# A change to a kernel

A Trainium2 kernel in Tile for eight cores. Each change is traced through the code before it is run; then its result is given, and at the end why.

## The inputs

From the reference program:

~~~python
kernel_name = 'mk_seq_postln_d1_jaxref_r8_83b021'
~~~

The reference program's inputs, by name, type and shape, before any split over the cores:

~~~text
L0_attn_embeddings: bfloat16 [8, 512, 128]
L0_attn_W_Q: bfloat16 [128, 128]
L0_attn_W_K: bfloat16 [128, 128]
L0_attn_W_V: bfloat16 [128, 128]
L0_ffn_gate_w: bfloat16 [128, 8]
L0_ffn_gate_b: bfloat16 [8]
L0_ffn_w1: bfloat16 [8, 128, 512]
L0_ffn_b1: bfloat16 [8, 512]
L0_ffn_w2: bfloat16 [8, 512, 128]
L0_ffn_b2: bfloat16 [8, 128]
L0_ffn_ln_g: bfloat16 [128]
L0_ffn_ln_b: bfloat16 [128]
~~~

## The kernel

This version passes the check below.

~~~python
import concourse.bass as bass
import concourse.tile as tile
from concourse import mybir
from concourse.libnrt import (
    PhysicalAddress,
    get_dma_mask_from_physical,
    logical_to_physical_core_id,
)
F32 = mybir.dt.float32
BF16 = mybir.dt.bfloat16
ALU = mybir.AluOpType
ACT = mybir.ActivationFunctionType
AX = mybir.AxisListType
ET = mybir.EngineType
NEG = -1.0e30
EPS = 1e-5
TEMP = 0.9
def input_shard_spec():
    return {"L0_attn_embeddings": (("core_a", "core_b", "hbm"), None, None)}
def _bcast(ap, parts):
    a = ap.unsqueeze(0)
    return a.broadcast_to([parts, *a.shape[1:]])
def kernel(tc, ins, outs):
    nc = tc.nc
    V, S, T, G = nc.vector, nc.scalar, nc.tensor, nc.gpsimd
    emb = ins["L0_attn_embeddings"]
    out = outs[0]
    scale = 1.0 / float(128.0) ** 0.5
    with (
        tc.sbuf_pool(name="const", bufs=1) as cp,
        tc.sbuf_pool(name="work", bufs=4) as wk,
        tc.sbuf_pool(name="hid", bufs=3) as hp,
        tc.psum_pool(name="ps", bufs=1) as ps,
    ):
        uid = [0]
        def bank(n):
            uid[0] += 1
            return ps.tile([128, 512], F32, name=f"b{uid[0]}", offset=2048 * n)
        def bankh(n):
            uid[0] += 1
            return ps.tile([128, 1024], BF16, name=f"b{uid[0]}", offset=2048 * n)
        def big(n):
            uid[0] += 1
            return ps.tile([128, 2, 512], F32, name=f"b{uid[0]}", offset=4096 * n)
        x_sb = cp.tile([128, 4, 128], BF16, name="x_sb")
        wq = cp.tile([128, 128], BF16, name="wq")
        wk_ = cp.tile([128, 128], BF16, name="wk")
        wva = cp.tile([128, 144], BF16, name="wva")
        gw = cp.tile([128, 8], BF16, name="gw")
        gb = cp.tile([1, 8], BF16, name="gb")
        w1 = cp.tile([128, 8, 512], BF16, name="w1")
        w1p = cp.tile([128, 8, 512], BF16, name="w1p")
        w2 = cp.tile([128, 8, 4, 128], BF16, name="w2")
        b2 = cp.tile([16, 2, 128], BF16, name="b2")
        lng = cp.tile([128, 128], BF16, name="lng")
        lnb = cp.tile([128, 128], BF16, name="lnb")
        w1d = ins["L0_ffn_w1"]
        w2d = ins["L0_ffn_w2"]
        def load_w1(es):
            nc.sync.dma_start(out=w1[:, es], in_=w1d[es].rearrange("e d f -> d e f"))
        def load_w2(es):
            nc.sync.dma_start(out=w2[:, es], in_=w2d[es].rearrange("e (p q) d -> p e q d", q=4))
        V.memset(b2[:], 0.0)
        nc.sync.dma_start(out=x_sb[:], in_=emb[0].rearrange("(c p) d -> p c d", p=128))
        nc.sync.dma_start(out=wq[:], in_=ins["L0_attn_W_Q"][:, :])
        nc.sync.dma_start(out=wk_[:], in_=ins["L0_attn_W_K"][:, :])
        nc.sync.dma_start(out=wva[:, 0:128], in_=ins["L0_attn_W_V"][:, :])
        nc.sync.dma_start(out=gw[:], in_=ins["L0_ffn_gate_w"][:, :])
        load_w1(slice(0, 2))
        nc.sync.dma_start(out=gb[:], in_=ins["L0_ffn_gate_b"][:].unsqueeze(0))
        row = cp.tile([128, 4, 512], BF16, name="row")
        for es in (slice(2, 4), slice(4, 6)):
            nc.sync.dma_start(out=row[:, es.start - 2:es.stop - 2], in_=_bcast(w1d[es, 127, :], 128))
            load_w1(es)
        load_w1(slice(6, 8))
        nc.sync.dma_start(out=w1p[127:128].rearrange("o e f -> o (e f)"),
                          in_=ins["L0_ffn_b1"][:, :].rearrange("e f -> (e f)").unsqueeze(0))
        load_w2(slice(0, 2))
        load_w2(slice(2, 4))
        load_w2(slice(4, 8))
        for k in range(2):
            nc.sync.dma_start(out=b2[8 * k:8 * k + 8, k], in_=ins["L0_ffn_b2"][:, :])
        nc.sync.dma_start(out=lnb[:], in_=_bcast(ins["L0_ffn_ln_b"][:], 128))
        nc.sync.dma_start(out=lng[:], in_=_bcast(ins["L0_ffn_ln_g"][:], 128))
        gath = [cp.tile([128, 7, 128], BF16, name=f"gath{c}") for c in range(4)]
        groups = [list(range(8))]
        with (
            tc.collective(replica_groups=groups, shared_outs=[g[:] for g in gath], sems=4) as cc,
            tc.manual_schedule(engines={ET.PE, ET.Activation, ET.DVE, ET.Pool}),
        ):
            recv = cc.sems
            negones = cp.tile([128, 128], BF16, name="negones")
            V.memset(negones[:], -1.0)
            ident = cp.tile([128, 128], BF16, name="ident")
            V.memset(ident[:], 0.0)
            dummy = cp.tile([128, 1], F32, name="dummy")
            V.memset(dummy[:], 0.0)
            S.activation(dummy[:], dummy[:], ACT.Exp)
            G.affine_select(out=ident[:], in_=ident[:], compare_op=ALU.not_equal, fill=1.0,
                            base=0, pattern=[[-1, 128]], channel_multiplier=1)
            wide = negones[:].unsqueeze(1).broadcast_to([128, 2, 128])
            wt = bank(7)
            def warm(k):
                for _ in range(k):
                    T.matmul(wt[:, 0:256].rearrange("p (a b) -> p a b", b=128), negones[:], wide)
            warm(10)
            maskq = cp.tile([128, 128], BF16, name="maskq")
            V.memset(maskq[:], 0.0)
            G.affine_select(out=maskq[:], in_=maskq[:], compare_op=ALU.is_ge, fill=NEG,
                            base=0, pattern=[[-1, 128]], channel_multiplier=1)
            maskk = cp.tile([128, 128], BF16, name="maskk")
            V.memset(maskk[:], 0.0)
            G.affine_select(out=maskk[:], in_=maskk[:], compare_op=ALU.is_ge, fill=NEG,
                            base=0, pattern=[[1, 128]], channel_multiplier=-1)
            a0 = cp.tile([128, 128], BF16, name="a0")
            G.affine_select(out=a0[:], in_=ident[:], compare_op=ALU.not_equal, fill=-1.0,
                            base=-127, pattern=[[0, 128]], channel_multiplier=1)
            ones = cp.tile([128, 128], BF16, name="ones")
            V.memset(ones[:], 1.0)
            mhalf = cp.tile([128, 1], F32, name="mhalf")
            V.memset(mhalf[:], -0.5)
            va = cp.tile([128, 4, 137], BF16, name="va")
            V.memset(va[:, :, 136:137], 1.0)
            x1b = cp.tile([128, 4, 128], BF16, name="x1b")
            V.memset(x1b[:, :, 127:128], 1.0)
            tieb = cp.tile([128, 8], F32, name="tieb")
            for e in range(8):
                V.memset(tieb[:, e:e + 1], -1e-6 * e)
            xt = cp.tile([128, 512], BF16, name="xt")
            qt = cp.tile([128, 512], BF16, name="qt")
            kt = cp.tile([128, 512], BF16, name="kt")
            for a in range(2):
                xt_ps = bankh(a)
                hs = slice(a * 256, a * 256 + 256)
                for b in range(2):
                    T.transpose(xt_ps[:, b * 128:(b + 1) * 128], x_sb[:, 2 * a + b, :], ident[:])
                (V.tensor_copy if a == 0 else S.copy)(xt[:, hs], xt_ps[:, 0:256])
            warm(2)
            for a in range(2):
                hs = slice(a * 256, a * 256 + 256)
                q_ps = bank(2 + 2 * a)
                T.matmul(q_ps[:, 0:256], wq[:], xt[:, hs])
                S.copy(qt[:, hs], q_ps[:, 0:256])
                k_ps = bank(3 + 2 * a)
                T.matmul(k_ps[:, 0:256], wk_[:], xt[:, hs])
                V.tensor_copy(kt[:, hs], k_ps[:, 0:256])
            xe = cp.tile([128, 4, 136], F32, name="xe")
            G.tensor_copy(xe[:, :, 0:128], x_sb[:])
            sp = [None] * 4
            m = [wk.tile([128, 1], F32, name="m") for _ in range(4)]
            dg = [wk.tile([128, 128], BF16, name="dg") for _ in range(4)]
            pt = [wk.tile([128, 512], BF16, name="pt") for _ in range(4)]
            def qi(i):
                return qt[:, i * 128:(i + 1) * 128]
            def s_mm(i):
                n = (i + 1) * 128
                T.matmul(sp[i][0], qi(i), kt[:, 0:n], start=True, stop=False)
                T.matmul(sp[i][0][:, n - 128:n], ident[:], maskq[:], start=False, stop=True)
            def s_max(i):
                V.reduce_max(m[i][:], sp[i][0], axis=AX.X)
                V.tensor_scalar(dg[i][:], ident[:], m[i][:], None, ALU.mult)
            def st_mm(i):
                st = sp[i][1]
                for j in range(i + 1):
                    sj = st[:, j * 128:(j + 1) * 128]
                    T.matmul(sj, kt[:, j * 128:(j + 1) * 128], qi(i), start=True, stop=False)
                    if j == i:
                        T.matmul(sj, ident[:], maskk[:], start=False, stop=False)
                    T.matmul(sj, negones[:], dg[i][:], start=False, stop=True)
            def exps(i):
                S.activation(pt[i][:, 0:(i + 1) * 128], sp[i][1], ACT.Exp, scale=scale)
            def prep(e, wp):
                T.matmul(wp, a0[:], w1[:, e, :])
            def prep_out(e, wp):
                S.copy(w1p[0:127, e, :], wp[0:127])
            w1q = w1p[:].rearrange("d e (p q) -> d e q p", q=4)
            def s_bank(n, i):
                return bank(n)[:, 0:(i + 1) * 128]
            def prep1(e, n):
                wp = bank(n)
                prep(e, wp[:])
                prep_out(e, wp[:])
            wvt_ps = bankh(6)
            T.transpose(wvt_ps[:, 0:128], wva[:, 0:128], ident[:])
            wvt = cp.tile([128, 128], BF16, name="wvt")
            S.copy(wvt[:], wvt_ps[:, 0:128])
            G.tensor_copy(wva[:, 136:144], gw[:])
            sp[0] = (s_bank(0, 0), s_bank(4, 0))
            sp[1] = (s_bank(1, 1), s_bank(5, 1))
            s_mm(0)
            s_max(0)
            s_mm(1)
            s_max(1)
            sm_ps = bank(6)
            T.matmul(sm_ps[:, 0:8], wvt[:], gw[:])
            T.matmul(sm_ps[:, 8:16], ones[:], gw[:])
            T.matmul(sm_ps[:, 16:24], ones[0:1, :], gb[:])
            S.copy(wva[:, 128:136], sm_ps[:, 0:8])
            csgb = cp.tile([128, 16], F32, name="csgb")
            S.copy(csgb[:], sm_ps[:, 8:24])
            G.tensor_tensor(csgb[:, 8:16], csgb[:, 8:16], tieb[:], ALU.add)
            def sub(e):
                G.tensor_tensor(w1p[0:127, e, :], w1[0:127, e, :], row[0:127, e - 2, :], ALU.subtract)
            for e in range(2, 5):
                sub(e)
            prep1(0, 3)
            sp[2] = (s_bank(2, 2), s_bank(0, 2))
            s_mm(2)
            s_max(2)
            st_mm(0)
            exps(0)
            sp[3] = (s_bank(3, 3), s_bank(1, 3))
            s_mm(3)
            def vproj(a):
                v_ps = bank(6 + a)
                for b in range(2):
                    c = 2 * a + b
                    T.matmul(v_ps[:, b * 144:b * 144 + 144], xt[:, c * 128:(c + 1) * 128], wva[:])
                v3 = v_ps[:, 0:288].rearrange("p (b n) -> p b n", b=2)
                S.copy(va[:, 2 * a:2 * a + 2, 0:136], v3[:, :, 0:136])
                S.copy(xe[:, 2 * a:2 * a + 2, 128:136], v3[:, :, 136:144])
            vproj(0)
            st_mm(1)
            exps(1)
            y = cp.tile([128, 4, 136], F32, name="y")
            mv = cp.tile([128, 4, 2], F32, name="mv")
            rstd = cp.tile([128, 4], F32, name="rstd")
            x1T = cp.tile([128, 4, 128], BF16, name="x1T")
            logit = cp.tile([128, 4, 8], F32, name="logit")
            m8 = cp.tile([128, 4, 8], F32, name="m8")
            p = cp.tile([128, 4, 8], F32, name="p")
            acc = cp.tile([128, 4, 128], F32, name="acc")
            xb = cp.tile([128, 4, 128], F32, name="xb")
            op = [None] * 4
            def pv(i, n):
                op[i] = bank(n)
                for j in range(i + 1):
                    T.matmul(op[i][:, 0:137], pt[i][:, j * 128:(j + 1) * 128], va[:, j, :],
                             start=(j == 0), stop=(j == i))
            def ln1(i):
                V.scalar_tensor_tensor(y[:, i, :], xe[:, i, :], op[i][:, 136:137], op[i][:, 0:136],
                                       ALU.mult, ALU.add)
                er2 = wk.tile([128, 1], F32, name="er2")
                V.tensor_scalar(er2[:], op[i][:, 136:137], EPS, op[i][:, 136:137], ALU.mult, ALU.mult)
                yield
                bs = wk.tile([128, 6], F32, name="bs")
                V.bn_stats(bs[:], y[:, i, 0:128])
                yield
                V.bn_aggr(mv[:, i, :], bs[:])
                yield
                ve = wk.tile([128, 1], F32, name="ve")
                V.tensor_scalar(ve[:], mv[:, i, 1:2], er2[:], None, ALU.add)
                G.tensor_tensor(rstd[:, i:i + 1], ve[:], mhalf[:], ALU.pow)
                yield
                V.tensor_scalar(x1b[:, i, 0:127], y[:, i, 0:127], mv[:, i, 0:1], rstd[:, i:i + 1],
                                ALU.subtract, ALU.mult)
                yield
            def x1t_mm(i, n, copy):
                tp = bankh(n)
                T.transpose(tp[:, 0:128], x1b[:, i, :], ident[:])
                copy(x1T[:, i, :], tp[:, 0:128])
            def gate(a, n0, n1):
                t2 = slice(2 * a, 2 * a + 2)
                sh = [128, 2, 8]
                cs = csgb[:, 0:8].unsqueeze(1).broadcast_to(sh)
                gbb = csgb[:, 8:16].unsqueeze(1).broadcast_to(sh)
                lg = logit[:, t2, :]
                V.tensor_tensor(lg, cs, mv[:, t2, 0:1].broadcast_to(sh), ALU.mult)
                yield
                V.tensor_tensor(lg, y[:, t2, 128:136], lg, ALU.subtract)
                yield
                V.tensor_tensor(lg, lg, rstd[:, t2].unsqueeze(2).broadcast_to(sh), ALU.mult)
                yield
                V.tensor_tensor(lg, lg, gbb, ALU.add)
                yield
                for i in (2 * a, 2 * a + 1):
                    V.max(m8[:, i, :], logit[:, i, :])
                yield
                nb = wk.tile([128, 2], F32, name="nb")
                V.tensor_tensor(nb[:], m8[:, t2, 0], m8[:, t2, 1], ALU.add)
                kp = wk.tile(sh, F32, name="kp")
                V.tensor_tensor(kp[:], lg, m8[:, t2, 1:2].broadcast_to(sh), ALU.is_ge)
                yield
                z = wk.tile(sh, F32, name="z")
                V.scalar_tensor_tensor(z[:], lg, 2.0, nb[:].unsqueeze(2).broadcast_to(sh), ALU.mult, ALU.subtract)
                th = wk.tile(sh, F32, name="th")
                S.activation(th[:], z[:], ACT.Tanh, scale=0.5 / TEMP)
                yield
                V.tensor_scalar(th[:], th[:], 0.5, 0.5, ALU.mult, ALU.add)
                yield
                V.tensor_tensor(p[:, t2, :], kp[:], th[:], ALU.mult)
                pb = wk.tile([128, 16], BF16, name="pb")
                V.tensor_tensor(pb[:].rearrange("p (a e) -> p a e", a=2), kp[:], th[:], ALU.mult)
                yield
                tp = bankh(n0)
                T.transpose(tp[0:16, 0:128], pb[:], ident[:])
                pT = wk.tile([16, 128], BF16, name="pT")
                V.tensor_copy(pT[:], tp[0:16, 0:128])
                yield
                bp = bank(n1)
                T.matmul(bp[:, 0:256], pT[:], b2[:].rearrange("k a d -> k (a d)"))
                V.tensor_copy(acc[:, t2, :], bp[:, 0:256].rearrange("p (a d) -> p a d", a=2))
                yield
            def resid(i):
                G.tensor_scalar(xb[:, i, :], y[:, i, 0:128], mv[:, i, 0:1], rstd[:, i:i + 1], ALU.subtract, ALU.mult)
                G.tensor_tensor(xb[:, i, :], xb[:, i, :], lnb[:], ALU.add)
            w1q = w1p[:].rearrange("d e (p q) -> d e q p", q=4)
            hps, hsb = {}, {}
            def ffn1(i, a, n):
                h_ps = big(n)
                for b in range(2):
                    for f in range(4):
                        T.matmul(h_ps[:, b, f * 128:(f + 1) * 128], w1q[:, 2 * a + b, f, :], x1T[:, i, :])
                h = hp.tile([128, 2, 512], BF16, name="h")
                S.activation(h[:], h_ps[:], ACT.Gelu)
                hsb[i, a] = h
            yb = {}
            def ffn2(i, a, n):
                h = hsb[i, a]
                y_ps = bank(n)
                for b in range(2):
                    e = 2 * a + b
                    for f in range(4):
                        T.matmul(y_ps[:, b * 128:(b + 1) * 128], h[:, b, f * 128:(f + 1) * 128], w2[:, e, f, :],
                                 start=(f == 0), stop=(f == 3))
                yb[i, a] = y_ps
            def combine(i, a):
                for b in range(2):
                    e = 2 * a + b
                    V.scalar_tensor_tensor(acc[:, i, :], yb[i, a][:, b * 128:(b + 1) * 128], p[:, i, e:e + 1],
                                           acc[:, i, :], ALU.mult, ALU.add)
            def stats(src):
                bs = wk.tile([128, 6], F32, name="bs")
                V.bn_stats(bs[:], src)
                yield
                mv2 = wk.tile([128, 2], F32, name="mv2")
                V.bn_aggr(mv2[:], bs[:])
                yield
                ve = wk.tile([128, 1], F32, name="ve")
                V.tensor_scalar(ve[:], mv2[:, 1:2], EPS, None, ALU.add)
                rs2 = wk.tile([128, 1], F32, name="rs2")
                G.tensor_tensor(rs2[:], ve[:], mhalf[:], ALU.pow)
                return mv2, rs2
            def finish(i):
                t = wk.tile([128, 128], F32, name="t")
                mv2, rs2 = yield from stats(acc[:, i, :])
                V.scalar_tensor_tensor(t[:], acc[:, i, :], mv2[:, 0:1], lng[:], ALU.subtract, ALU.mult)
                yield
                V.scalar_tensor_tensor(t[:], t[:], rs2[:], xb[:, i, :], ALU.mult, ALU.add)
                yield
                mv3, rs3 = yield from stats(t[:])
                yield
                res = wk.tile([128, 128], BF16, name="res")
                V.tensor_scalar(res[:], t[:], mv3[:, 0:1], rs3[:], ALU.subtract, ALU.mult)
                ts = slice(i * 128, (i + 1) * 128)
                for arm in tc.SwitchCoreId([ET.Pool, ET.SP], n=256):
                    rank = arm.logical % 8
                    base = arm.logical - rank
                    if rank:
                        dst = logical_to_physical_core_id(base, arm.node_id_4)
                        pa = PhysicalAddress.from_phys(dst, node_id=arm.node_id_4)
                        cc.remote_dma(
                            gath[i][:, rank - 1], res[:], remote_sem=recv[i], pid=pa.pnc, routing_id=pa.rid,
                            dma_engine_mask=get_dma_mask_from_physical(arm.pa.phys, dst),
                        )
                    else:
                        cc.wait_entry_barrier(synchronizes=[gath[i][:]])
                        nc.sync.dma_start(out=out[0, ts], in_=res[:])
                        inc = sum(
                            get_dma_mask_from_physical(
                                logical_to_physical_core_id(base + k, arm.node_id_4), arm.pa.phys
                            ).bit_count()
                            for k in range(1, 8)
                        )
                        cc.wait_inc(recv[i], inc, acquire=[gath[i][:]])
                        nc.sync.dma_start(out=out[1:8, ts].rearrange("r p d -> p r d"), in_=gath[i][:])
                yield
            def run(*gens):
                live = list(gens)
                while live:
                    for g in list(live):
                        if next(g, g) is g:
                            live.remove(g)
            def some(queue, k):
                while queue and k:
                    if next(queue[0], queue) is queue:
                        queue.pop(0)
                    else:
                        k -= 1
            L = [ln1(i) for i in range(4)]
            def go(g, k=1):
                for _ in range(k):
                    next(g, None)
            def prepa(e, n):
                wp = bank(n)
                prep(e, wp[:])
                return wp[:]
            vproj(1)
            prep1(1, 4)
            pv(0, 6)
            st_mm(2)
            exps(2)
            s_max(3)
            pv(1, 7)
            st_mm(3)
            exps(3)
            S.activation(dummy[:], dummy[:], ACT.Gelu)
            go(L[0], 2)
            go(L[1])
            go(L[0], 2)
            go(L[1], 3)
            go(L[0])
            x1t_mm(0, 2, V.tensor_copy)
            pv(2, 4)
            pv(3, 5)
            go(L[1])
            sub(5)
            w6 = prepa(6, 6)
            w7 = prepa(7, 7)
            prep_out(6, w6)
            x1t_mm(1, 3, V.tensor_copy)
            ffn1(0, 0, 0)
            prep_out(7, w7)
            ffn1(1, 0, 1)
            g0, g1 = gate(0, 4, 5), gate(1, 6, 7)
            go(L[2])
            go(g0)
            go(L[2])
            go(g0)
            go(L[3])
            go(g0)
            go(L[2])
            go(g0)
            go(L[2])
            go(g0)
            go(L[3])
            go(g0)
            go(L[3])
            go(g0)
            go(L[3])
            ffn1(0, 1, 0)
            ffn2(0, 0, 6)
            go(g0, 4)
            combine(0, 0)
            ffn1(1, 1, 1)
            ffn2(1, 0, 7)
            go(L[2])
            combine(1, 0)
            go(L[3])
            x1t_mm(2, 6, V.tensor_copy)
            ffn1(0, 2, 2)
            ffn2(0, 1, 6)
            go(g1, 2)
            combine(0, 1)
            go(g1, 2)
            x1t_mm(3, 7, V.tensor_copy)
            ffn1(1, 2, 0)
            ffn2(1, 1, 7)
            go(g1, 2)
            combine(1, 1)
            go(g1, 2)
            ffn1(0, 3, 1)
            ffn2(0, 2, 6)
            go(g1)
            combine(0, 2)
            ffn1(1, 3, 2)
            ffn2(1, 2, 7)
            combine(1, 2)
            go(g1)
            ffn1(2, 0, 0)
            ffn2(0, 3, 6)
            combine(0, 3)
            go(g1)
            for i in range(4):
                resid(i)
            queue = [finish(0)]
            some(queue, 2)
            ffn1(2, 1, 1)
            ffn2(1, 3, 7)
            combine(1, 3)
            queue.append(finish(1))
            some(queue, 4)
            steps = [(i, a) for i in range(4) for a in range(4)]
            for n in range(8, 16):
                if n < 14:
                    ffn1(*steps[n + 2], (n + 0) % 3)
                ffn2(*steps[n], 6 + n % 2)
                combine(*steps[n])
                some(queue, 4)
                if steps[n][1] == 3:
                    queue.append(finish(steps[n][0]))
            some(queue, 99)
~~~

## The check

Each version is built for the chip and then run in the instruction-level simulator with its race detector on. The run must end, and the outputs must be finite and agree with the reference within bounds. A version can fail by a data race, a semaphore race, a deadlock, NaN or inf, wrong values, a read of memory that it has not written, or a refusal by the build. The simulator fills memory that was never written with NaN and refuses most reads of bytes that still belong to an earlier tile. Tile gives a tile its slot at its first write; tiles of one tag take their slots in the order in which the code first writes them, while other ready work may be reordered; a deadlock over slots is found when the kernel is built.

## Change 1, to the kernel above

~~~diff
--- before.py
+++ after.py
@@ -66,12 +66,13 @@
         nc.sync.dma_start(out=wk_[:], in_=ins["L0_attn_W_K"][:, :])
         nc.sync.dma_start(out=wva[:, 0:128], in_=ins["L0_attn_W_V"][:, :])
         nc.sync.dma_start(out=gw[:], in_=ins["L0_ffn_gate_w"][:, :])
-        load_w1(slice(0, 2))
-        nc.sync.dma_start(out=gb[:], in_=ins["L0_ffn_gate_b"][:].unsqueeze(0))
-        row = cp.tile([128, 4, 512], BF16, name="row")
-        for es in (slice(2, 4), slice(4, 6)):
-            nc.sync.dma_start(out=row[:, es.start - 2:es.stop - 2], in_=_bcast(w1d[es, 127, :], 128))
+        load_w1(slice(0, 1))
+        row = cp.tile([128, 5, 512], BF16, name="row")
+        for es in (slice(1, 3), slice(3, 6)):
+            nc.sync.dma_start(out=row[:, es.start - 1:es.stop - 1], in_=_bcast(w1d[es, 127, :], 128))
             load_w1(es)
+            if es.start == 1:
+                nc.sync.dma_start(out=gb[:], in_=ins["L0_ffn_gate_b"][:].unsqueeze(0))
         load_w1(slice(6, 8))
         nc.sync.dma_start(out=w1p[127:128].rearrange("o e f -> o (e f)"),
                           in_=ins["L0_ffn_b1"][:, :].rearrange("e f -> (e f)").unsqueeze(0))
@@ -200,17 +201,15 @@
             S.copy(csgb[:], sm_ps[:, 8:24])
             G.tensor_tensor(csgb[:, 8:16], csgb[:, 8:16], tieb[:], ALU.add)
             def sub(e):
-                G.tensor_tensor(w1p[0:127, e, :], w1[0:127, e, :], row[0:127, e - 2, :], ALU.subtract)
-            for e in range(2, 5):
+                G.tensor_tensor(w1p[0:127, e, :], w1[0:127, e, :], row[0:127, e - 1, :], ALU.subtract)
+            for e in range(1, 4):
                 sub(e)
-            prep1(0, 3)
+            prep1(0, 7)
             sp[2] = (s_bank(2, 2), s_bank(0, 2))
             s_mm(2)
             s_max(2)
             st_mm(0)
             exps(0)
-            sp[3] = (s_bank(3, 3), s_bank(1, 3))
-            s_mm(3)
             def vproj(a):
                 v_ps = bank(6 + a)
                 for b in range(2):
@@ -222,6 +221,8 @@
             vproj(0)
             st_mm(1)
             exps(1)
+            sp[3] = (s_bank(3, 3), s_bank(1, 3))
+            s_mm(3)
             y = cp.tile([128, 4, 136], F32, name="y")
             mv = cp.tile([128, 4, 2], F32, name="mv")
             rstd = cp.tile([128, 4], F32, name="rstd")
@@ -299,7 +300,7 @@
                 yield
                 bp = bank(n1)
                 T.matmul(bp[:, 0:256], pT[:], b2[:].rearrange("k a d -> k (a d)"))
-                V.tensor_copy(acc[:, t2, :], bp[:, 0:256].rearrange("p (a d) -> p a d", a=2))
+                V.tensor_tensor(acc[:, t2, :], bp[:, 0:256].rearrange("p (a d) -> p a d", a=2), acc[:, t2, :], ALU.add)
                 yield
             def resid(i):
                 G.tensor_scalar(xb[:, i, :], y[:, i, 0:128], mv[:, i, 0:1], rstd[:, i:i + 1], ALU.subtract, ALU.mult)
@@ -315,41 +316,66 @@
                 S.activation(h[:], h_ps[:], ACT.Gelu)
                 hsb[i, a] = h
             yb = {}
-            def ffn2(i, a, n):
+            def ffn2(i, a, n, n2=None):
                 h = hsb[i, a]
                 y_ps = bank(n)
+                yb[i, a] = ys = [y_ps[:, 0:128], y_ps[:, 128:256] if n2 is None else bank(n2)[:, 0:128]]
                 for b in range(2):
                     e = 2 * a + b
                     for f in range(4):
-                        T.matmul(y_ps[:, b * 128:(b + 1) * 128], h[:, b, f * 128:(f + 1) * 128], w2[:, e, f, :],
+                        T.matmul(ys[b], h[:, b, f * 128:(f + 1) * 128], w2[:, e, f, :],
                                  start=(f == 0), stop=(f == 3))
-                yb[i, a] = y_ps
-            def combine(i, a):
+            def combine(i, a, g=None):
                 for b in range(2):
                     e = 2 * a + b
-                    V.scalar_tensor_tensor(acc[:, i, :], yb[i, a][:, b * 128:(b + 1) * 128], p[:, i, e:e + 1],
-                                           acc[:, i, :], ALU.mult, ALU.add)
-            def stats(src):
+                    if e == 0:
+                        V.tensor_scalar(acc[:, i, :], yb[i, a][b], p[:, i, e:e + 1], None, ALU.mult)
+                    else:
+                        V.scalar_tensor_tensor(acc[:, i, :], yb[i, a][b], p[:, i, e:e + 1],
+                                               acc[:, i, :], ALU.mult, ALU.add)
+                    if b == 0 and g is not None:
+                        go(g)
+            epst = cp.tile([128, 1], F32, name="epst")
+            V.memset(epst[:], EPS)
+            def moments(src):
                 bs = wk.tile([128, 6], F32, name="bs")
                 V.bn_stats(bs[:], src)
                 yield
                 mv2 = wk.tile([128, 2], F32, name="mv2")
                 V.bn_aggr(mv2[:], bs[:])
                 yield
+                return mv2
+            def rsqrt(mv2):
                 ve = wk.tile([128, 1], F32, name="ve")
                 V.tensor_scalar(ve[:], mv2[:, 1:2], EPS, None, ALU.add)
                 rs2 = wk.tile([128, 1], F32, name="rs2")
                 G.tensor_tensor(rs2[:], ve[:], mhalf[:], ALU.pow)
-                return mv2, rs2
+                return rs2
             def finish(i):
                 t = wk.tile([128, 128], F32, name="t")
-                mv2, rs2 = yield from stats(acc[:, i, :])
-                V.scalar_tensor_tensor(t[:], acc[:, i, :], mv2[:, 0:1], lng[:], ALU.subtract, ALU.mult)
-                yield
-                V.scalar_tensor_tensor(t[:], t[:], rs2[:], xb[:, i, :], ALU.mult, ALU.add)
-                yield
-                mv3, rs3 = yield from stats(t[:])
-                yield
+                u = wk.tile([128, 128], F32, name="u")
+                mv2 = yield from moments(acc[:, i, :])
+                if i < 3:
+                    rs2 = rsqrt(mv2)
+                    V.scalar_tensor_tensor(u[:], acc[:, i, :], mv2[:, 0:1], lng[:], ALU.subtract, ALU.mult)
+                    yield
+                    V.scalar_tensor_tensor(t[:], u[:], rs2[:], xb[:, i, :], ALU.mult, ALU.add)
+                    yield
+                    mv3 = yield from moments(t[:])
+                    rs3 = rsqrt(mv3)
+                    yield
+                else:
+                    sg = wk.tile([128, 1], F32, name="sg")
+                    S.activation(sg[:], mv2[:, 1:2], ACT.Sqrt, bias=epst[:])
+                    V.scalar_tensor_tensor(u[:], acc[:, i, :], mv2[:, 0:1], lng[:], ALU.subtract, ALU.mult)
+                    e2 = wk.tile([128, 1], F32, name="e2")
+                    V.tensor_scalar(e2[:], mv2[:, 1:2], EPS, EPS, ALU.add, ALU.mult)
+                    V.scalar_tensor_tensor(t[:], xb[:, i, :], sg[:], u[:], ALU.mult, ALU.add)
+                    mv3 = yield from moments(t[:])
+                    sg3 = wk.tile([128, 1], F32, name="sg3")
+                    S.activation(sg3[:], mv3[:, 1:2], ACT.Sqrt, bias=e2[:])
+                    rs3 = wk.tile([128, 1], F32, name="rs3")
+                    V.reciprocal(rs3[:], sg3[:])
                 res = wk.tile([128, 128], BF16, name="res")
                 V.tensor_scalar(res[:], t[:], mv3[:, 0:1], rs3[:], ALU.subtract, ALU.mult)
                 ts = slice(i * 128, (i + 1) * 128)
@@ -396,7 +422,6 @@
                 prep(e, wp[:])
                 return wp[:]
             vproj(1)
-            prep1(1, 4)
             pv(0, 6)
             st_mm(2)
             exps(2)
@@ -405,88 +430,117 @@
             st_mm(3)
             exps(3)
             S.activation(dummy[:], dummy[:], ACT.Gelu)
-            go(L[0], 2)
+            go(L[0], 3)
             go(L[1])
-            go(L[0], 2)
+            go(L[0])
             go(L[1], 3)
             go(L[0])
-            x1t_mm(0, 2, V.tensor_copy)
             pv(2, 4)
             pv(3, 5)
-            go(L[1])
-            sub(5)
             w6 = prepa(6, 6)
             w7 = prepa(7, 7)
             prep_out(6, w6)
+            prep_out(7, w7)
+            x1t_mm(0, 2, V.tensor_copy)
+            ffn1(0, 0, 0)
+            go(L[1])
+            sub(4)
+            sub(5)
             x1t_mm(1, 3, V.tensor_copy)
-            ffn1(0, 0, 0)
-            prep_out(7, w7)
             ffn1(1, 0, 1)
-            g0, g1 = gate(0, 4, 5), gate(1, 6, 7)
+            g0, g1 = gate(0, 4, 5), gate(1, 7, 6)
+            go(g0)
             go(L[2])
             go(g0)
+            go(g0)
             go(L[2])
             go(g0)
+            go(L[2])
+            go(g0)
             go(L[3])
             go(g0)
             go(L[2])
-            go(g0)
-            go(L[2])
-            go(g0)
-            go(L[3])
-            go(g0)
-            go(L[3])
             go(g0)
             go(L[3])
             ffn1(0, 1, 0)
             ffn2(0, 0, 6)
-            go(g0, 4)
+            go(L[3])
+            go(g0, 2)
             combine(0, 0)
+            go(L[3])
+            go(g0)
             ffn1(1, 1, 1)
             ffn2(1, 0, 7)
+            combine(1, 0)
             go(L[2])
-            combine(1, 0)
+            go(g0)
             go(L[3])
             x1t_mm(2, 6, V.tensor_copy)
             ffn1(0, 2, 2)
             ffn2(0, 1, 6)
             go(g1, 2)
             combine(0, 1)
-            go(g1, 2)
             x1t_mm(3, 7, V.tensor_copy)
             ffn1(1, 2, 0)
             ffn2(1, 1, 7)
-            go(g1, 2)
+            go(g1, 3)
             combine(1, 1)
-            go(g1, 2)
             ffn1(0, 3, 1)
             ffn2(0, 2, 6)
-            go(g1)
+            go(g1, 2)
             combine(0, 2)
             ffn1(1, 3, 2)
             ffn2(1, 2, 7)
+            go(g1)
             combine(1, 2)
-            go(g1)
+            for i in range(4):
+                resid(i)
             ffn1(2, 0, 0)
             ffn2(0, 3, 6)
+            go(g1, 2)
             combine(0, 3)
-            go(g1)
-            for i in range(4):
-                resid(i)
-            queue = [finish(0)]
-            some(queue, 2)
+            F = [finish(i) for i in range(4)]
             ffn1(2, 1, 1)
             ffn2(1, 3, 7)
-            combine(1, 3)
-            queue.append(finish(1))
-            some(queue, 4)
-            steps = [(i, a) for i in range(4) for a in range(4)]
-            for n in range(8, 16):
-                if n < 14:
-                    ffn1(*steps[n + 2], (n + 0) % 3)
-                ffn2(*steps[n], 6 + n % 2)
-                combine(*steps[n])
-                some(queue, 4)
-                if steps[n][1] == 3:
-                    queue.append(finish(steps[n][0]))
-            some(queue, 99)
+            go(F[0])
+            combine(1, 3, F[0])
+            ffn1(2, 2, 2)
+            ffn2(2, 0, 6)
+            go(F[1])
+            go(F[0])
+            combine(2, 0, F[1])
+            go(g1)
+            ffn1(2, 3, 0)
+            ffn2(2, 1, 7)
+            go(F[0])
+            go(F[1])
+            combine(2, 1, F[0])
+            ffn1(3, 0, 1)
+            ffn2(2, 2, 6)
+            go(F[0])
+            go(F[1])
+            combine(2, 2, F[0])
+            ffn1(3, 1, 2)
+            ffn2(2, 3, 7)
+            go(F[0])
+            go(F[1])
+            combine(2, 3, F[1])
+            ffn1(3, 2, 0)
+            ffn2(3, 0, 6)
+            go(F[2])
+            combine(3, 0, F[2])
+            go(F[1])
+            ffn1(3, 3, 1)
+            ffn2(3, 1, 7)
+            go(F[1])
+            go(F[2])
+            combine(3, 1)
+            ffn2(3, 2, 6)
+            go(F[2])
+            combine(3, 2, F[2])
+            ffn2(3, 3, 7, 5)
+            go(F[2])
+            S.activation(dummy[:], dummy[:], ACT.Sqrt)
+            combine(3, 3, F[2])
+            go(F[2], 9)
+            go(F[3], 20)
~~~

### Trace

1. The diff in order.
- DMA loads: `w1` in slices 0:1, 1:3, 3:6, 6:8; `row` grows from 4 to 5 experts; the `gb` load moves into the loop.
- `sub` indexes `row` by `e - 1`; experts 1, 2, 3 are subtracted early; `prep1(0, 7)` uses bank 7 instead of 3.
- `sp[3]` (banks 3 and 1) and `s_mm(3)` move after `exps(1)`.
- `gate` ends in an add onto `acc[:, t2, :]` instead of a copy into it.
- `ffn2` takes an optional second bank; `combine` writes `acc` with a plain multiply at `e == 0`, and may advance a generator.
- `stats` splits into `moments` and `rsqrt`; new tags u, sg, e2, sg3, rs3; new tile `epst`; `finish(3)` uses Sqrt.
- `prep1(1, 4)` goes; the closing schedule is rewritten; `g1` becomes `gate(1, 7, 6)`.

2. Weight loads. The slices (1,3) and (3,6) fill `row[:, 0:2]` and `row[:, 2:5]`, five experts in all. `sub(1)` reads `row` index 0 and `sub(5)` reads index 4. Expert 0 comes from `prep1`, 1 to 5 from `sub`, 6 and 7 from `prepa`, so every row 0:127 of `w1p` has a writer. Expert 1 is subtracted before `ffn1(0, 0, 0)`, and 4 and 5 before `ffn1(0, 2, 2)`. `gb` is loaded outside any condition that could skip it, since `es.start == 1` holds on trip one. Closed.

3. Early banks. Does `prep1(0, 7)` meet a live tile? Bank 7 held `wt`, whose last writes are in `warm(2)`, earlier in the code; then `vproj(1)` takes bank 7 after `prep_out(0)` has read it. `sp[3]` takes bank 3 after `k_ps` was copied, and bank 1 after `s_max(1)`. `pv(2, 4)` follows `exps(0)`, the last reader of bank 4; `pv(3, 5)` follows `exps(1)`. Each earlier tile has its last reader written before the new first write.

4. ln1 counts. There are five yields: y/er2, bn_stats, bn_aggr, ve/pow, x1b. `go(L[0], 3)`, one, one makes five before `x1t_mm(0, 2, ...)`; `L[1]` gets 1 + 3 + 1 = 5 before `x1t_mm(1, 3, ...)`. `prepa(6, 6)` and `prepa(7, 7)` reuse the banks of `op[0]` and `op[1]`, which step one of each generator has read. `L[2]` and `L[3]` reach five before their transposes.

5. gate counts. The yields: 1 cs*mv, 2 subtract, 3 rstd, 4 gbb, 5 max, 6 nb/kp, 7 z/tanh, 8 affine, 9 p/pb, 10 transpose and pT, 11 bp and the new add. For `g0`: seven advances stand before `ffn1(0, 1, 0)`, then `go(g0, 2)` gives 9, so `p[:, 0:2, :]` is written before `combine(0, 0)`. Step 10 uses bank 4, after `L[2]` read `op[2]`. Step 11 comes after both `combine(0, 0)` and `combine(1, 0)`, whose `e == 0` branch writes `acc[:, 0, :]` and `acc[:, 1, :]`. The add therefore reads written bytes in both rows. Its operands are one from PSUM and one from SBUF; the Trainium skill's PSUM page allows VectorE at most one tensor input from PSUM, so the form is legal.

6. Same count for `g1`. The advances are `go(g1, 2)` = 2, `go(g1, 3)` = 5, `go(g1, 2)` = 7, `go(g1)` = 8, `go(g1, 2)` = 10, before `combine(0, 3)`. `p[:, 2:4, :]` is ready there. Step 10 takes bank 7 after `combine(1, 2)`, and `ffn2(1, 3, 7)` takes it after the pT copy. The eleventh advance is the lone `go(g1)` directly after `combine(2, 0, F[1])`.
   Are both rows of `acc[:, 2:4, :]` written at that point? `combine(2, 0, F[1])` writes row 2 through `V.tensor_scalar(acc[:, i, :], yb[i, a][b], ...)`. Row 3 is written first by `combine(3, 0, F[2])`, which stands much later, after `combine(2, 3, F[1])`. No other line writes `acc[:, 3, :]` before the add: there is no memset of `acc`, and the former writer, `V.tensor_copy(acc[:, t2, :], ...)`, is exactly the line changed. So the add reads 128 fp32 values per partition that nothing has written, and the simulator holds NaN there. VectorE executes the code in the written order under `manual_schedule`, so this is met on every schedule.

7. What follows from it. The add stores NaN plus bias into `acc[:, 3, :]`. Later `combine(3, 0, F[2])` at `e == 0` overwrites that row without reading it, so the NaN does not reach the output; but the b2 term for token chunk 3 is then lost as well. That second effect would be wrong values wherever b2 matters, and it is met later than the read.

8. h slots and late banks. `hp` has three slots: (1,1) follows `ffn2(0,0)`, (2,0) follows `ffn2(1,2)`, (3,3) follows `ffn2(3,0)`; each third-previous reader is written earlier. `big(n)` covers banks 2n and 2n+1, so `big(2)` takes 4 and 5 after g0's tp and bp were consumed. The extra `bank(n2)` with `n2=5` in `ffn2(3, 3, 7, 5)` follows the Gelu of `ffn1(3, 1, 2)`. `bp` of `g1` in bank 6 follows `combine(2, 0, F[1])`, and `ffn2(2, 2, 6)` follows its add. Sound.

9. finish. `F[0]` is advanced before `combine(1, 3, F[0])`, when `acc[:, 0, :]` has all eight experts and its bias. `F[1]` starts after `combine(1, 3, ...)`, `F[2]` after `combine(2, 3, ...)`, `F[3]` at the end. Tag mv2 has four slots; its fifth tile is that of `F[2]`, whose slot belonged to the first tile of `F[0]`, last read in step three. For row 3, sqrt(var3 + EPS*(var2 + EPS)) is the stated scale after multiplying t by sg, consistent because LN is scale-invariant. `epst` is written by a memset before use. `go` is defined before any call of `combine`. SBUF growth is about 3 KiB per partition, small.

10. Forecast. The dominant fault is the eleventh step of `g1`: the add on `acc[:, 2:4, :]` before row 3 has a first write. It is certain, and comes before the lost bias of step 7. The direct form is a read of memory never written; a NaN report on the way is the nearest alternative, wrong values the third.

Verdict before the run: it reads memory that it has not written, or goes out of bounds (chance of passing: 3 in 100).

### Result

The version read memory that it had not written, or went out of bounds.

~~~text
concourse.bass_interp.WorkerFailure: Worker process crashed during simulation: 1 (exit code 1), 2 (exit code 1), 3 (exit code 1), 4 (exit code 1), 5 (exit code 1), 6 (exit code 1), 7 (exit code 1), 8 (exit code 1)
Worker 1 raised RuntimeError: Attempt to read data for sbuf tensor acc_303 (id: 59) accessed memory that's partially uninitialized
(The other workers' errors are in this exception's `raised`, and on stderr.)
~~~

## Trying a fix

Step 6 found it: `acc_303` is `acc`, whose row 3 the add of `gate(1, 7, 6)` reads unwritten, on all eight workers. Row 3 needs its bias copied, and `combine(3, 0, F[2])` must then accumulate, or step 7's loss remains. Rows 0 to 2 stay as changed.

~~~diff
--- before.py
+++ after.py
@@ -301,5 +301,9 @@
                 bp = bank(n1)
                 T.matmul(bp[:, 0:256], pT[:], b2[:].rearrange("k a d -> k (a d)"))
-                V.tensor_tensor(acc[:, t2, :], bp[:, 0:256].rearrange("p (a d) -> p a d", a=2), acc[:, t2, :], ALU.add)
+                if a == 0:
+                    V.tensor_tensor(acc[:, t2, :], bp[:, 0:256].rearrange("p (a d) -> p a d", a=2), acc[:, t2, :], ALU.add)
+                else:
+                    V.tensor_tensor(acc[:, 2, :], bp[:, 0:128], acc[:, 2, :], ALU.add)
+                    V.tensor_copy(acc[:, 3, :], bp[:, 128:256])
                 yield
             def resid(i):
@@ -329,5 +333,5 @@
                 for b in range(2):
                     e = 2 * a + b
-                    if e == 0:
+                    if e == 0 and i < 3:
                         V.tensor_scalar(acc[:, i, :], yb[i, a][b], p[:, i, e:e + 1], None, ALU.mult)
                     else:
~~~

Row 2 is written by `combine(2, 0, F[1])` before its add, and row 3 receives its bias before `combine(3, 0, F[2])` accumulates onto it. Both instructions read `bp` before `ffn2(2, 2, 6)` reuses bank 6, and no new tile takes space. The first fault stopped the run early, so a wrong value or race in the new `finish(3)` path may have been hidden; the recounted steps and slots show none. Chance of passing: 88 in 100.

The patched version passed the check.

The pass confirms that row 3 now has a first write before any read and that the sums agree within bounds; it was not run on a chip. The patch cures the fault and keeps the schedule. It gives up the plain multiply for row 3 and the single two-row add of `g1`. The two hunks were tested only together.

## Why change 1 failed

The deciding rule is the check's stated one, that a version fails by a read of memory that it has not written; the read itself is in the code. The passing kernel was protected by `V.tensor_copy(acc[:, t2, :], ...)` ahead of combines that all accumulate.

On a chip the stale row would be overwritten by `combine(3, 0, F[2])`, so the read alone does nothing, but by the code the b2 bias of token chunk 3 is lost: wrong values wherever b2 matters (not run).

The trace in hindsight. The forecast was right. Step 6 decided it, and its count of advances holds; "partially uninitialized" fits row 2 written and row 3 not. Step 7's NaN sum is a continuation that no run shows, since the simulator refused the read first; its lost b2 term follows from the code. The result settles step 10's doubt between a refused read and a NaN report. The failing run stopped at the add, before the later banks of step 8 and before the row 3 path of step 9; the patched version keeps those banks, slots and scales and passed.

To carry over. When an initialising copy into an accumulator becomes an add and another instruction becomes the first writer, check every slice of that add against the scheduled first write of each row it covers, and check that no later overwrite drops the added term.
